# Routed expert phase: slot count reduced by one, expert numbers kept in registers across pipeline steps on the tensor engine, and activation work reordered on the scalar engine

A Trainium2 kernel in raw Bass, reviewed for correctness before it was run.

## The reference

~~~python
import numpy as np
import jax
import jax.numpy as jnp
def _softmax(x, axis=-1):
    return jax.nn.softmax(x, axis=axis)
def _gelu(x):
    return jax.nn.gelu(x, approximate=True)
def _silu(x):
    return jax.nn.silu(x)
def _sigmoid(x):
    return jax.nn.sigmoid(x)
def _layernorm(x, axis=-1, eps=1e-05):
    m = jnp.mean(x, axis=axis, keepdims=True)
    v = jnp.var(x, axis=axis, keepdims=True)
    return (x - m) / jnp.sqrt(v + eps)
def _scatter_add(tgt, idx, src, axis=0):
    return tgt.at[idx].add(src)
def _segment_sum(src, seg, n):
    return jax.ops.segment_sum(src, seg, n)
kernel_name = 'mk_vit_tower_d1_tok_img768_r4_baa32f'
def setup_inputs(seed: int=0):
    np.random.seed(seed)
    _w = jnp.asarray
    def _rec_inputs():
        import jax
        import jax.numpy as jnp
        _rk = jax.random.key(seed)
        x = -0.000356955 + 1 * jax.random.normal(jax.random.fold_in(_rk, 1), (128, 3, 64, 64), jnp.float32)
        return x
    x = _rec_inputs()
    def _L0_tok_setup():
        import jax, jax.numpy as jnp
        import numpy as np
        PATCH = 16
        EMBED = 192
        IN_DIM = PATCH * PATCH * 3
        def extract_patches(x, p):
            B, C, H, Wd = x.shape
            h, w = (H // p, Wd // p)
            xr = x.reshape(B, C, h, p, w, p)
            xr = xr.transpose(0, 2, 4, 3, 5, 1)
            return xr.reshape(B, h * w, p * p * C)
        key = jax.random.key(seed)
        kx, kw, kb = jax.random.split(key, 3)
        x = jax.random.normal(kx, (128, 3, 224, 224), dtype=jnp.float32)
        bound = 1.0 / np.sqrt(IN_DIM)
        W = jax.random.uniform(kw, (EMBED, IN_DIM), jnp.float32, -bound, bound)
        b = jax.random.uniform(kb, (EMBED,), jnp.float32, -bound, bound)
        return {'x': x, 'W': W, 'b': b}
    _L0_tok_all = _L0_tok_setup()
    _L0_tok_in = {k: v for k, v in _L0_tok_all.items() if k in ('W', 'b')}
    del _L0_tok_all
    def _L0_attn_setup():
        import jax, jax.numpy as jnp
        import numpy as np
        N_HEAD = 12
        def _rotate_half(x):
            x_even = x[..., ::2]
            x_odd = x[..., 1::2]
            return jnp.stack((-x_odd, x_even), axis=-1).reshape(x.shape)
        def _rope_tables(T, D, dtype):
            inv_freq = 1.0 / 10000.0 ** (jnp.arange(0, D, 2, dtype=jnp.float32) / D)
            freqs = jnp.arange(T, dtype=jnp.float32)[:, None] * inv_freq[None, :]
            cos = jnp.repeat(jnp.cos(freqs), 2, axis=-1).astype(dtype)
            sin = jnp.repeat(jnp.sin(freqs), 2, axis=-1).astype(dtype)
            return (cos, sin)
        key = jax.random.key(seed)
        ks = jax.random.split(key, 5)
        B, T, C = (8, 256, 192)
        return {'x': jax.random.normal(ks[0], (B, T, C), dtype=jnp.float32), 'W_attn': jax.random.normal(ks[1], (C, 3 * C), dtype=jnp.float32) * C ** (-0.5), 'b_attn': jax.random.normal(ks[2], (3 * C,), dtype=jnp.float32) * 0.02, 'W_proj': jax.random.normal(ks[3], (C, C), dtype=jnp.float32) * C ** (-0.5), 'b_proj': jax.random.normal(ks[4], (C,), dtype=jnp.float32) * 0.02}
    _L0_attn_all = _L0_attn_setup()
    _L0_attn_in = {k: v for k, v in _L0_attn_all.items() if k in ('W_attn', 'b_attn', 'W_proj', 'b_proj')}
    del _L0_attn_all
    def _L0_ffn_setup():
        import jax, jax.numpy as jnp
        import numpy as np
        E = 16
        K = 4
        H = 192
        I = 384
        LIMIT = 7.0
        ALPHA = 1.702
        EPS = 1e-05
        def rmsnorm(x, scale):
            xf = x.astype(jnp.float32)
            inv = jax.lax.rsqrt(jnp.mean(xf * xf, axis=-1, keepdims=True) + EPS)
            return (xf * inv).astype(x.dtype) * scale
        def swiglu(x, limit=LIMIT, alpha=ALPHA):
            x_glu = x[..., ::2]
            x_lin = x[..., 1::2]
            x_glu = jnp.minimum(x_glu, limit)
            x_lin = jnp.clip(x_lin, -limit, limit)
            return x_glu * jax.nn.sigmoid(alpha * x_glu) * (x_lin + 1.0)
        key = jax.random.key(seed)
        ks = jax.random.split(key, 7)
        s = 0.02
        return {'x': jax.random.normal(ks[0], (2, 256, H), dtype=jnp.float32), 'norm_scale': jnp.ones((H,), dtype=jnp.float32), 'gate_w': jax.random.normal(ks[1], (E, H), dtype=jnp.float32) * s, 'gate_b': jnp.zeros((E,), dtype=jnp.float32), 'mlp1_w': jax.random.normal(ks[2], (E, 2 * I, H), dtype=jnp.float32) * s, 'mlp1_b': jax.random.normal(ks[3], (E, 2 * I), dtype=jnp.float32) * s, 'mlp2_w': jax.random.normal(ks[4], (E, H, I), dtype=jnp.float32) * s, 'mlp2_b': jax.random.normal(ks[5], (E, H), dtype=jnp.float32) * s}
    _L0_ffn_all = _L0_ffn_setup()
    _L0_ffn_in = {k: v for k, v in _L0_ffn_all.items() if k in ('norm_scale', 'gate_w', 'gate_b', 'mlp1_w', 'mlp1_b', 'mlp2_w', 'mlp2_b')}
    del _L0_ffn_all
    return {'x': x, 'L0_tok_W': _L0_tok_in['W'], 'L0_tok_b': _L0_tok_in['b'], 'L0_attn_W_attn': _L0_attn_in['W_attn'], 'L0_attn_b_attn': _L0_attn_in['b_attn'], 'L0_attn_W_proj': _L0_attn_in['W_proj'], 'L0_attn_b_proj': _L0_attn_in['b_proj'], 'L0_ffn_norm_scale': _L0_ffn_in['norm_scale'], 'L0_ffn_gate_w': _L0_ffn_in['gate_w'], 'L0_ffn_gate_b': _L0_ffn_in['gate_b'], 'L0_ffn_mlp1_w': _L0_ffn_in['mlp1_w'], 'L0_ffn_mlp1_b': _L0_ffn_in['mlp1_b'], 'L0_ffn_mlp2_w': _L0_ffn_in['mlp2_w'], 'L0_ffn_mlp2_b': _L0_ffn_in['mlp2_b']}
def reference(x, L0_tok_W, L0_tok_b, L0_attn_W_attn, L0_attn_b_attn, L0_attn_W_proj, L0_attn_b_proj, L0_ffn_norm_scale, L0_ffn_gate_w, L0_ffn_gate_b, L0_ffn_mlp1_w, L0_ffn_mlp1_b, L0_ffn_mlp2_w, L0_ffn_mlp2_b):
    import jax
    import jax.numpy as jnp
    def _L0_tok_ref(x, W, b):
        import jax, jax.numpy as jnp
        import numpy as np
        PATCH = 16
        EMBED = 192
        IN_DIM = PATCH * PATCH * 3
        def extract_patches(x, p):
            B, C, H, Wd = x.shape
            h, w = (H // p, Wd // p)
            xr = x.reshape(B, C, h, p, w, p)
            xr = xr.transpose(0, 2, 4, 3, 5, 1)
            return xr.reshape(B, h * w, p * p * C)
        patches = extract_patches(x, PATCH)
        return jnp.einsum('bnd,ed->bne', patches, W) + b
    def _L0_attn_ref(x, W_attn, b_attn, W_proj, b_proj):
        import jax, jax.numpy as jnp
        import numpy as np
        N_HEAD = 12
        def _rotate_half(x):
            x_even = x[..., ::2]
            x_odd = x[..., 1::2]
            return jnp.stack((-x_odd, x_even), axis=-1).reshape(x.shape)
        def _rope_tables(T, D, dtype):
            inv_freq = 1.0 / 10000.0 ** (jnp.arange(0, D, 2, dtype=jnp.float32) / D)
            freqs = jnp.arange(T, dtype=jnp.float32)[:, None] * inv_freq[None, :]
            cos = jnp.repeat(jnp.cos(freqs), 2, axis=-1).astype(dtype)
            sin = jnp.repeat(jnp.sin(freqs), 2, axis=-1).astype(dtype)
            return (cos, sin)
        B, T, C = x.shape
        H = N_HEAD
        D = C // H
        qkv = x @ W_attn + b_attn
        q, k, v = jnp.split(qkv, 3, axis=-1)
        q = q.reshape(B, T, H, D).transpose(0, 2, 1, 3)
        k = k.reshape(B, T, H, D).transpose(0, 2, 1, 3)
        v = v.reshape(B, T, H, D).transpose(0, 2, 1, 3)
        cos, sin = _rope_tables(T, D, x.dtype)
        q = q * cos + _rotate_half(q) * sin
        k = k * cos + _rotate_half(k) * sin
        att = jnp.einsum('bhqd,bhkd->bhqk', q, k) * D ** (-0.5)
        causal = jnp.tril(jnp.ones((T, T), dtype=bool))
        att = jnp.where(causal, att, -jnp.inf)
        att = jax.nn.softmax(att, axis=-1)
        y = jnp.einsum('bhqk,bhkd->bhqd', att, v)
        y = y.transpose(0, 2, 1, 3).reshape(B, T, C)
        return y @ W_proj + b_proj
    def _L0_ffn_ref(x, norm_scale, gate_w, gate_b, mlp1_w, mlp1_b, mlp2_w, mlp2_b):
        import jax, jax.numpy as jnp
        import numpy as np
        E = 16
        K = 4
        H = 192
        I = 384
        LIMIT = 7.0
        ALPHA = 1.702
        EPS = 1e-05
        def rmsnorm(x, scale):
            xf = x.astype(jnp.float32)
            inv = jax.lax.rsqrt(jnp.mean(xf * xf, axis=-1, keepdims=True) + EPS)
            return (xf * inv).astype(x.dtype) * scale
        def swiglu(x, limit=LIMIT, alpha=ALPHA):
            x_glu = x[..., ::2]
            x_lin = x[..., 1::2]
            x_glu = jnp.minimum(x_glu, limit)
            x_lin = jnp.clip(x_lin, -limit, limit)
            return x_glu * jax.nn.sigmoid(alpha * x_glu) * (x_lin + 1.0)
        B, T, _ = x.shape
        t = rmsnorm(x, norm_scale)
        g = jnp.einsum('bth,eh->bte', t, gate_w) + gate_b
        top_vals, top_idx = jax.lax.top_k(g, K)
        route_w = jax.nn.softmax(top_vals, axis=-1)
        t_flat = t.reshape(B * T, H)
        idx_flat = top_idx.reshape(B * T, K)
        w_flat = route_w.reshape(B * T, K)
        onehot = jax.nn.one_hot(idx_flat, E, dtype=t_flat.dtype)
        comb = jnp.einsum('nke,nk->ne', onehot, w_flat)
        h = jnp.einsum('nh,ech->nec', t_flat, mlp1_w) + mlp1_b
        a = swiglu(h)
        y = jnp.einsum('nec,ehc->neh', a, mlp2_w) + mlp2_b
        out_flat = jnp.einsum('neh,ne->nh', y, comb)
        return x + out_flat.reshape(B, T, H)
    h = _L0_tok_ref(x, L0_tok_W, L0_tok_b)
    h = h + _L0_attn_ref(_layernorm(h, axis=-1), L0_attn_W_attn, L0_attn_b_attn, L0_attn_W_proj, L0_attn_b_proj)
    h = h + _L0_ffn_ref(_layernorm(h, axis=-1), L0_ffn_norm_scale, L0_ffn_gate_w, L0_ffn_gate_b, L0_ffn_mlp1_w, L0_ffn_mlp1_b, L0_ffn_mlp2_w, L0_ffn_mlp2_b)
    return h
_drawn_inputs = setup_inputs
def setup_inputs(seed=0):
    import zlib
    import numpy as np
    out = dict(_drawn_inputs(seed))
    spreads = {'L0_ffn_norm_scale': (1.0, 0.6), 'L0_ffn_gate_b': (0.0, 0.755)}
    factors = {'L0_ffn_gate_w': 3.59,
     'L0_ffn_mlp1_w': 3.26,
     'L0_ffn_mlp1_b': 8.0,
     'L0_ffn_mlp2_w': 3.166,
     'L0_ffn_mlp2_b': 8.0}
    for name, (base, spread) in spreads.items():
        noise = np.random.default_rng([zlib.crc32(name.encode()), seed]).standard_normal(out[name].shape)
        drawn = base * np.exp(spread * noise) if base else spread * noise
        out[name] = jnp.asarray(drawn.astype(out[name].dtype))
    for name, factor in factors.items():
        out[name] = (out[name] * factor).astype(out[name].dtype)
    return out
~~~

## The kernel before

This version passed the check below.

Parts that the change does not touch are left out, as marked.

~~~python
from contextlib import ExitStack
import numpy as np
import concourse.bass as bass
from concourse import mybir
ALU = mybir.AluOpType
ACT = mybir.ActivationFunctionType
AX_X = mybir.AxisListType.X
F32 = mybir.dt.float32
BF16 = mybir.dt.bfloat16
I32 = mybir.dt.int32
U32 = mybir.dt.uint32
P = 128
TOKENS = 2048
TILES = TOKENS // P
SEQ = 16
IMGS = P // SEQ
DIM = 192
HALF = DIM // 2
PATCH = 768
PCH = PATCH // P
HEADS, HD = 12, 16
HH = HEADS // 2
EXPERTS, TOPK = 16, 4
INNER = 384
ICH = INNER // P
EPS = 1e-5
LIMIT, ALPHA = 7.0, 1.702
NEG = -1e30
REGION = TOKENS + P
SPARE = EXPERTS * REGION
SLOTS = TOKENS * TOPK // P + EXPERTS
ROW = 212
W_AT, ID_AT = DIM, DIM + EXPERTS
TABLE_STEPS = 12
GROUP = 32
YCH = HEADS // (P // GROUP)
V_N = DIM + HD
STAGES = 7
R_STAGES = 3
C_COLS = {}
_at = 0
for _name, _n in (("ident", P), ("cos", HD), ("sin", HD), ("head", HH), ("image", IMGS), ("causal", SEQ),
                  ("expert", EXPERTS), ("region", EXPERTS), ("grow", EXPERTS), ("tile", 1), ("pad", 1),
                  ("before", P), ("token", TILES)):
    C_COLS[_name] = (_at, _at + _n)
    _at += _n
C_N = _at
def shape_constants():
    c = np.zeros((P, C_N), np.float32)
    def put(name, value):
        a, b = C_COLS[name]
        c[:, a:b] = value
    p = np.arange(P)
    inv = (1.0 / np.float32(10000.0) ** (np.arange(0, HD, 2, dtype=np.float32) / np.float32(HD))).astype(np.float32)
    angle = ((p % SEQ).astype(np.float32)[:, None] * inv[None, :]).astype(np.float32)
    put("ident", np.eye(P))
    put("cos", np.repeat(np.cos(angle), 2, axis=1))
    put("sin", np.repeat(np.sin(angle), 2, axis=1) * np.tile([-1.0, 1.0], HD // 2))
    put("head", (p[:, None] // HD) == np.arange(HH)[None, :])
    put("image", (p[:, None] // SEQ) == np.arange(IMGS)[None, :])
    put("causal", np.where(np.arange(SEQ)[None, :] > (p % SEQ)[:, None], NEG, 0.0))
    put("expert", np.arange(EXPERTS)[None, :])
    put("region", np.arange(EXPERTS)[None, :] * REGION)
    put("grow", REGION)
    put("tile", p[:, None])
    put("pad", TOKENS + p[:, None])
    put("before", p[:, None] < p[None, :])
    put("token", p[:, None] + P * np.arange(TILES)[None, :])
    return c
def build(nc, x, consts, w_tok, b_tok, w_qkv, b_qkv, w_proj, nscale, w_gate, b_gate,
          w1, b1, w2, b2, out):
    routed = nc.dram_tensor("routed_rows", (SPARE + P, ROW), F32, kind="Internal").ap()
    with ExitStack() as ctx:
        def sb(name, shape, dt=F32):
            return ctx.enter_context(nc.sbuf_tensor(name, shape, dt))
        def bank(name):
            return ctx.enter_context(nc.psum_tensor(name, [P, 512], F32))
        def sem(name):
            return ctx.enter_context(nc.semaphore(name))
        banks = [bank(f"bank{i}") for i in range(8)]
        cst = sb("cst", [P, C_N])
        def const(name, rows=P):
            a, b = C_COLS[name]
            return cst[0:rows, a:b]
        ident = const("ident")
        w1_sb = sb("w1_sb", [HALF + 1, 2, EXPERTS, 2 * INNER])
        w2_sb = sb("w2_sb", [P, EXPERTS, ICH, DIM])
        wtok_sb = sb("wtok_sb", [P, PCH, DIM])
        wqkv_sb = sb("wqkv_sb", [HALF + 1, 2, 3 * DIM])
        wproj_sb = sb("wproj_sb", [P, YCH, DIM])
        wgate_sb = sb("wgate_sb", [HALF + 1, 2, EXPERTS])
        b2_sb = sb("b2_sb", [EXPERTS, DIM])
        btok_bc = sb("btok_bc", [P, DIM])
        nscale_bc = sb("nscale_bc", [P, DIM])
        power = sb("power", [P, 1])
        ones_bf = sb("ones_bf", [P, P], BF16)
        before_bf = sb("before_bf", [P, P], BF16)
        token_i = sb("token_i", [P, TILES], I32)
        pad_row = sb("pad_row", [P, ROW])
        h0 = sb("h0", [P, TILES, DIM])
        base = h0
        v_sb = sb("v_sb", [P, 2, 2 * DIM])
        x_sb = [sb(f"x_sb{i}", [P, PCH, P]) for i in range(2)]
        stats1, mv1, ve1, rstd1 = sb("stats1", [P, 6]), sb("mv1", [P, 2]), sb("ve1", [P, 1]), sb("rstd1", [P, 1])
        xn = sb("xn", [P, DIM])
        xnT = sb("xnT", [HALF + 1, 2, P])
        rope_c, rope_s = sb("rope_c", [P, 2 * DIM]), sb("rope_s", [P, 2 * DIM])
        qk = sb("qk", [P, 2 * DIM])
        kT = sb("kT", [HALF, 2, P])
        q_spread_all = sb("q_spread", [P, 2, IMGS, HH * SEQ])
        q_spread = q_spread_all[0:HALF]
        sc1, sc2, prob, probn = (sb(n, [HALF, 2 * IMGS, SEQ]) for n in ("sc1", "sc2", "prob", "probn"))
        rmax, rsum, rinv = (sb(n, [HALF, 2 * IMGS]) for n in ("rmax", "rsum", "rinv"))
        p_spread = sb("p_spread", [P, HEADS, P])
        yT = sb("yT", [P, YCH, P])
        h1 = sb("h1", [P, DIM])
# ... lines 117 to 120 left out
        tT = sb("tT", [HALF + 1, 2, P])
        top_v, top_i, top_f = sb("top_v", [P, 8]), sb("top_i", [P, 8], U32), sb("top_f", [P, TOPK])
        top_d, top_e, top_w = sb("top_d", [P, TOPK]), sb("top_e", [P, TOPK]), sb("top_w", [P, TOPK])
        esum, einv = sb("esum", [P, 1]), sb("einv", [P, 1])
        onehot = sb("onehot", [P, TOPK, EXPERTS])
        onehot_w = sb("onehot_w", [P, TOPK, EXPERTS])
        onehot_r = sb("onehot_r", [P, TOPK, EXPERTS])
        comb = sb("comb", [P, EXPERTS])
        combT = sb("combT", [EXPERTS, P])
        chosen = sb("chosen", [P, EXPERTS], BF16)
        chosen_before = sb("chosen_before", [P, EXPERTS], BF16)
        place = sb("place", [P, EXPERTS])
        row_f = sb("row_f", [P, TOPK])
        row_i = sb("row_i", [P, TOPK], I32)
        cnt = sb("cnt", [P, EXPERTS])
        cnt_i, cnt_i2 = sb("cnt_i", [P, EXPERTS], I32), sb("cnt_i2", [P, EXPERTS], I32)
# ... lines 137 to 139 left out
        of_tile = sb("of_tile", [P, 4])
        table_i = sb("table_i", [1, 2, SLOTS], I32)
        ones_f = sb("ones_f", [P, EXPERTS])
        NX = 4
        rows = [wtok_sb[:].rearrange("p c d -> p (c d)")[:, ROW * i:ROW * (i + 1)] for i in range(NX)]
        rT = [wqkv_sb[:, i, 0:2 * P].rearrange("p (c t) -> p c t", c=2) for i in range(2)]
        row_w, row_id = sb("row_w", [P, NX]), sb("row_id", [P, NX], I32)
        glu, sig = ([q_spread_all[:, i, 4 * b:4 * b + 4, :].rearrange("p a d -> p (a d)")
                     for b in range(2)] for i in range(2))
        lin = [v_sb[:, b, 0:INNER] for b in range(2)]
        act_sb = [p_spread[:, ICH * b:ICH * (b + 1), :].rearrange("p c t -> p (c t)") for b in range(2)]
        aT = [p_spread[:, HEADS // 2 + ICH * b:HEADS // 2 + ICH * (b + 1), :] for b in range(2)]
        y_out = [x_sb[b // 2][:, 2 * (b % 2):2 * (b % 2) + 2, :].rearrange("p c t -> p (c t)")[:, 0:DIM]
                 for b in range(NX)]
        ps_e, ps_p = banks[0][:, 0:DIM], banks[0][:, DIM:2 * DIM]
        ps_cT = banks[0][0:EXPERTS, 2 * DIM:2 * DIM + P]
# ... lines 156 to 165 left out
        ps_s = banks[7][0:HALF, 0:2 * IMGS * SEQ].rearrange("p (c k) -> p c k", k=SEQ)
        ps_tab = banks[3][0:1, 0:2 * SLOTS]
        ps_glu, ps_lin = [banks[0], banks[1]], [banks[2], banks[3]]
        ps_rT, ps_aT, ps_yo = turned(4, 0), [banks[5], banks[6]], banks[7][:, 0:DIM]
        consts_in, wtok_in, wqkv_in, wsmall_in = sem("consts_in"), sem("wtok_in"), sem("wqkv_in"), sem("wsmall_in")
# ... lines 171 to 183 left out
        counted, table_step, fill_ready, table_turned, table_ready, pads_out = (
            sem(n) for n in ("counted", "table_step", "fill_ready", "table_turned", "table_ready", "pads_out"))
        rows_in = [sem(f"rows_in{i}") for i in range(NX)]
        r_names = ("rows_turned rT_ready glu_done lin_done glu_ready sig_ready lin_ready gl_ready act_ready "
                   "act_turned aT_ready experts_done y_out_ready noted added").split()
        r = {n: sem("r_" + n) for n in r_names}
        def wait(eng, semaphore, count):
            if not (isinstance(count, int) and count <= 0):
                eng.wait_ge(semaphore, count)
        def alone(eng):
            eng.nop(nofuse=True)
        def pipeline(eng, stages, tiles, step, unroll):
            first = -(-(stages - 1) // unroll) * unroll
            last = first + (tiles - first) // unroll * unroll
            def written_out(n):
                step(lambda k: n - k if 0 <= n - k < tiles else None,
                     lambda k, back=0: min(max(n - back - k + 1, 0), tiles), n)
            for n in range(first):
                written_out(n)
            with eng.Fori(first, last - unroll + 1, unroll) as n0:
                for u in range(unroll):
                    step(lambda k: n0 + (u - k), lambda k, back=0: n0 + (u - k + 1 - back), u)
            for n in range(last, tiles + stages - 1):
                written_out(n)
        block = ctx.enter_context(nc.Block())
        @block.sync
        def _(sp):
# ... lines 211 to 245 left out
            sp.dma_start(routed[SPARE:SPARE + P, :], pad_row[:]).then_inc(pads_out, 16)
            sp.dma_start(out[TOKENS:TOKENS + P, :], pad_row[:, 0:DIM]).then_inc(dump_out, 16)
            with sp.Fori(TILES - 8, TILES) as t:
                store_base(t)
# ... lines 250 to 253 left out
            sp.wait_ge(pads_out, 16 * (EXPERTS + 1))
            sp.wait_ge(s["scattered"], 16 * TOPK * TILES)
            sp.wait_ge(table_ready, 1)
            def load_rows(j, buf):
                wait(sp, r["rows_turned"], j - NX + 1)
                alone(sp)
                wait(sp, r["noted"], 2 * (j - NX + 1))
                alone(sp)
                at = sp.value_load(table_i[0:1, 1, bass.ds(j, 1)], min_val=0, max_val=SPARE)
                sp.dma_start(rows[buf], routed[bass.ds(at, P), :]).then_inc(rows_in[buf], 16)
            for j in range(NX):
                load_rows(j, j)
            with sp.Fori(NX, SLOTS - NX + 1, NX) as j0:
                for u in range(NX):
                    load_rows(j0 + u, u)
            sp.wait_ge(r["added"], 16 * SLOTS)
            sp.wait_ge(base_out, 16 * TILES)
        @block.tensor
        def _(pe):
# ... lines 273 to 336 left out
            def step(tile, seen, n):
# ... lines 338 to 341 left out
                if tile(0) is not None:
                    t = tile(0)
                    bank_free(("h0_ready", seen(0, 1)), ("combT_ready", seen(6, 1)), ("h1_ready", seen(4, 1)))
                    embed(t, par, 16 * (t // 2 + 1) if isinstance(t, int) else (t - par) * 8 + 16)
                if isinstance(tile(0), int) and tile(0) == 0:
                    pe.wait_ge(consts_in, 16)
                    pe.wait_ge(wqkv_in, 32)
                    pe.wait_ge(wsmall_in, 16 * 6)
                    pe.wait_ge(setup_pool, 3)
                    pe.wait_ge(setup_act, 2)
                    pe.wait_ge(setup_dve, 2)
                if tile(2) is not None:
                    bank_free(("q_spread_ready", seen(2, 1)), ("base_full", seen(6, 1)))
                    turn_halves(tile(2), ps_qT, qk[:, 0:DIM], "qk_ready", "q_turned")
                    bank_free(("kT_ready", seen(2, 1)), ("top_i_ready", seen(5, 1)))
                    turn_halves(tile(2), ps_kT, qk[:, DIM:2 * DIM], "qk_ready", "k_turned")
                if tile(3) is not None:
                    bank_free(("p_spread_ready", seen(3, 1)))
                    turn_probs(tile(3))
                if tile(4) is not None:
                    bank_free(("h1_ready", seen(4, 1)), ("combT_ready", seen(6, 1)), ("h0_ready", seen(0)))
                    project(tile(4))
                if tile(6) is not None:
                    bank_free(("place_ready", seen(6, 1)), ("yT_ready", seen(3, 1)))
                    rank(tile(6))
                if tile(5) is not None:
                    bank_free(("tT_ready", seen(5, 1)), ("xnT_ready", seen(1)))
                    turn_halves(tile(5), ps_tT, packet[(n - 5) % 2], "packet_ready", "packet_turned")
                if tile(1) is not None:
                    bank_free(("rope_s_ready", seen(1, 1)))
                    qk_product(tile(1))
                if tile(6) is not None:
                    bank_free(("combT_ready", seen(6, 1)), ("h0_ready", seen(0)), ("h1_ready", seen(4)))
                    turn_weights(tile(6))
                if tile(5) is not None:
                    bank_free(("top_i_ready", seen(5, 1)), ("kT_ready", seen(2)))
                    gate(tile(5))
                if tile(2) is not None:
                    bank_free(("sc1_ready", seen(2, 1)), ("v_ready", seen(1, 1)))
                    scores(tile(2))
                if tile(6) is not None:
                    bank_free(("base_full", seen(6, 1)), ("q_spread_ready", seen(2)))
                    experts_bias(tile(6))
                if tile(3) is not None:
                    bank_free(("yT_ready", seen(3, 1)), ("place_ready", seen(6)))
                    values(tile(3), (n - 3) % 2)
                if tile(1) is not None:
                    bank_free(("v_ready", seen(1, 1)), ("sc1_ready", seen(2)))
                    v_product(tile(1))
            pipeline(pe, STAGES, TILES, step, 2)
            pe.wait_ge(s["chosen_before_ready"], TILES + 1)
            mm(ps_cnt, ones_bf[:], chosen_before[:], start=True, stop=True).then_inc(counted, 1)
            pe.wait_ge(s["base_full"], TILES)
            pe.wait_ge(table_step, TABLE_STEPS)
            for i in range(2):
                last = mm(ps_tab[:, i * SLOTS:(i + 1) * SLOTS], of_tile[0:SLOTS, i:i + 1], ident[0:SLOTS, 0:SLOTS],
                          start=True, stop=True)
            last.then_inc(table_turned, 1)
            pe.wait_ge(table_ready, 1)
            pe.wait_ge(setup_dve, 4)
            pe.wait_ge(experts_in, 16 * 3 * EXPERTS)
            pe.wait_ge(s["base_full"], TILES)
            pe.wait_ge(s["row_i_ready"], TILES)
            def turn_rows(j, buf, count):
                pe.wait_ge(rows_in[buf], count)
                wait(pe, r["rT_ready"], j)
                for c in range(2):
                    last = turn(ps_rT[:, c, :], rows[buf][:, c * HALF:(c + 1) * HALF], ident)
                last.then_inc(r["rows_turned"], 1)
            def first_layer(j, buf, expert, part, dst, free, done):
                wait(pe, r[free], j - 1)
                a = part * INNER
                for c, k in ((0, HALF), (1, HALF + 1)):
                    last = mm(dst[buf % 2][:, 0:INNER], rT[buf % 2][0:k, c, :],
                              w1_sb[0:k, c, bass.ds(expert, 1), a:a + INNER].rearrange("p a f -> p (a f)"),
                              start=(c == 0), stop=(c == 1))
                last.then_inc(r[done], 1)
            def turn_act(j, buf):
                pe.wait_ge(r["act_ready"], j + 1)
                wait(pe, r["aT_ready"], j - 1)
                for c in range(ICH):
                    last = turn(ps_aT[buf % 2][:, c * P:(c + 1) * P], act_sb[buf % 2][:, c * P:(c + 1) * P], ident)
                last.then_inc(r["act_turned"], 1)
            def second_layer(j, buf, expert):
                pe.wait_ge(r["aT_ready"], j + 1)
                wait(pe, r["y_out_ready"], j)
                for c in range(ICH):
                    last = mm(ps_yo, aT[buf % 2][:, c, :],
                              w2_sb[:, bass.ds(expert, 1), c, :].rearrange("p a f -> p (a f)"),
                              start=(c == 0), stop=(c == ICH - 1))
                last.then_inc(r["experts_done"], 1)
            def expert_of(j):
                return pe.value_load(table_i[0:1, 0, bass.ds(j, 1)], min_val=0, max_val=EXPERTS - 1)
            def r_step(tile, seen, n):
                b0, b1_, b2_ = n % NX, (n - 1) % NX, (n - 2) % NX
                e1 = expert_of(tile(1)) if tile(1) is not None else None
                if tile(1) is not None:
                    pe.wait_ge(r["rT_ready"], tile(1) + 1)
                    first_layer(tile(1), b1_, e1, 0, ps_glu, "glu_ready", "glu_done")
                if tile(2) is not None:
                    turn_act(tile(2), b2_)
                if tile(0) is not None:
                    j = tile(0)
                    turn_rows(j, b0, 16 * (j // NX + 1) if isinstance(j, int) else (j - b0) * 4 + 16)
                if tile(1) is not None:
                    first_layer(tile(1), b1_, e1, 1, ps_lin, "lin_ready", "lin_done")
                if tile(2) is not None:
                    second_layer(tile(2), b2_, expert_of(tile(2)))
            pipeline(pe, R_STAGES, SLOTS, r_step, NX)
        @block.scalar
        def _(act):
            def copy(dst, src):
                return nc.scalar.activation(dst, src, ACT.Copy)
            for tile_T in (xnT, tT):
                act.wait_ge(setup_pool, 1)
                copy(tile_T[HALF:HALF + 1, 1, :], ones_bf[HALF:HALF + 1, :]).then_inc(setup_act, 1)
            def move(t, dst, src, done, free, ready):
                act.wait_ge(s[done], t + 1)
                wait(act, s[free], t)
                copy(dst, src).then_inc(s[ready], 1)
            def spread_queries(t):
                act.wait_ge(s["q_turned"], t + 1)
                wait(act, s["scores_done"], t)
                for h in range(HH):
                    last = nc.scalar.activation(
                        q_spread[:, :, :, h * SEQ:(h + 1) * SEQ], ps_qT.rearrange("p c (i q) -> p c i q", q=SEQ),
                        ACT.Copy, scale=const("head", HALF)[:, h:h + 1])
                last.then_inc(s["q_spread_ready"], 1)
            def spread_probs(t):
                act.wait_ge(s["p_turned"], t + 1)
                wait(act, s["pv_done"], t)
                for i in range(IMGS):
                    last = nc.scalar.activation(
                        p_spread[:, :, i * SEQ:(i + 1) * SEQ], ps_pT.rearrange("p (h q) -> p h q", q=SEQ),
                        ACT.Copy, scale=const("image")[:, i:i + 1])
                last.then_inc(s["p_spread_ready"], 1)
            def step(tile, seen, n):
                if tile(1) is not None:
                    move(tile(1), xnT[0:HALF], ps_xT, "xn_turned", "v_done", "xnT_ready")
                if tile(2) is not None:
                    spread_queries(tile(2))
                if tile(5) is not None:
                    move(tile(5), tT[0:HALF], ps_tT, "packet_turned", "gated", "tT_ready")
                if tile(2) is not None:
                    move(tile(2), kT[:], ps_kT, "k_turned", "scores_done", "kT_ready")
                if tile(3) is not None:
                    spread_probs(tile(3))
                if tile(6) is not None:
                    move(tile(6), combT[:], ps_cT, "comb_turned", "b2_done", "combT_ready")
                if tile(4) is not None:
                    t = tile(4)
                    act.wait_ge(s["x2_ready"], t + 1)
                    wait(act, s["msq_ready"], t)
                    nc.scalar.activation(x2sq[:], x2[:], ACT.Square, accum_out=ssq[:]).then_inc(s["ssq_ready"], 1)
                if tile(2) is not None:
                    t = tile(2)
                    act.wait_ge(s["sc2_ready"], t + 1)
                    wait(act, s["probn_ready"], t)
                    wait(act, s["rsum_ready"], t)
                    nc.scalar.activation(prob[:], sc2[:], ACT.Exp).then_inc(s["prob_ready"], 1)
                if tile(5) is not None:
                    t = tile(5)
                    act.wait_ge(s["top_d_ready"], t + 1)
                    wait(act, s["top_w_ready"], t)
                    nc.scalar.activation(top_e[:], top_d[:], ACT.Exp, accum_out=esum[:]).then_inc(s["top_e_ready"], 1)
                if tile(3) is not None:
                    move(tile(3), yT[:], ps_yT, "pv_done", "proj_done", "yT_ready")
                if tile(1) is not None:
                    t = tile(1)
                    act.wait_ge(s["v_done"], t + 1)
                    wait(act, s["pv_done"], t - 1)
                    copy(v_sb[:, (n - 1) % 2, 0:DIM], ps_v).then_inc(s["v_ready"], 1)
            pipeline(act, STAGES, TILES, step, 2)
            def r_step(tile, seen, n):
                if tile(1) is not None:
                    j, b = tile(1), (n - 1) % 2
                    act.wait_ge(r["glu_ready"], j + 1)
                    wait(act, r["act_ready"], j - 1)
                    nc.scalar.activation(sig[b], glu[b], ACT.Sigmoid, scale=ALPHA).then_inc(r["sig_ready"], 1)
                if tile(2) is not None:
                    j, b = tile(2), n % 2
                    act.wait_ge(r["act_turned"], j + 1)
                    wait(act, r["experts_done"], j - 1)
                    copy(aT[b].rearrange("p c t -> p (c t)"), ps_aT[b][:, 0:INNER]).then_inc(r["aT_ready"], 1)
                if tile(0) is not None:
                    j, b = tile(0), n % 2
                    act.wait_ge(r["rows_turned"], j + 1)
                    wait(act, r["lin_done"], j - 1)
                    copy(rT[b][0:HALF], ps_rT).then_inc(r["rT_ready"], 1)
            pipeline(act, R_STAGES, SLOTS, r_step, NX)
        @block.vector
        def _(dve):
            V = nc.vector
            V.memset(chosen_before[:], 0.0).then_inc(s["chosen_before_ready"], 1)
            dve.wait_ge(consts_in, 16)
            V.tensor_copy(before_bf[:], const("before")).then_inc(setup_dve, 1)
            V.tensor_copy(token_i[:], const("token")).then_inc(setup_dve, 1)
            dve.wait_ge(setup_pool, 2)
            V.tensor_copy(pad_row[:, ID_AT:ID_AT + 1].bitcast(I32), const("pad")).then_inc(pad_done, 1)
            dve.wait_ge(setup_pool, 3)
            dve.wait_ge(wsmall_in, 16 * 6)
            def embed_norm(t):
                dve.wait_ge(s["embedded"], t + 1)
                ht = h0[:, bass.ds(t, 1), :].rearrange("p a d -> p (a d)")
                V.tensor_tensor(ht, ps_e, btok_bc[:], ALU.add).then_inc(s["h0_ready"], 1)
                dve.wait_ge(s["h0_ready"], t + 1)
                alone(dve)
                V.bn_stats(stats1[:], ht).then_inc(s["stats1_ready"], 1)
                dve.wait_ge(s["stats1_ready"], t + 1)
                alone(dve)
                V.bn_aggr(mv1[:], stats1[:]).then_inc(s["mv1_ready"], 1)
            def norm(t):
                ht = h0[:, bass.ds(t, 1), :].rearrange("p a d -> p (a d)")
                dve.wait_ge(s["rstd1_ready"], t + 1)
                wait(dve, s["xn_turned"], t)
                V.tensor_scalar(xn[:], ht, mv1[:, 0:1], rstd1[:], ALU.subtract, ALU.mult).then_inc(s["xn_ready"], 1)
            def rope(t):
                dve.wait_ge(s["qk_done"], t + 1)
                view = ps_qk.rearrange("p (h f u) -> p h f u", h=2 * HEADS, u=2)
                cos = const("cos").unsqueeze(1).to_broadcast([P, 2 * HEADS, HD])
                sin = const("sin").rearrange("p (f u) -> p f u", u=2).unsqueeze(1).to_broadcast(
                    [P, 2 * HEADS, HD // 2, 2])
                V.tensor_tensor(rope_c[:].rearrange("p (h d) -> p h d", d=HD),
                                ps_qk.rearrange("p (h d) -> p h d", d=HD), cos, ALU.mult
                                ).then_inc(s["rope_c_ready"], 1)
                V.tensor_tensor(rope_s[:].rearrange("p (h f u) -> p h f u", h=2 * HEADS, u=2),
                                view[:, :, :, ::-1], sin, ALU.mult).then_inc(s["rope_s_ready"], 1)
                dve.wait_ge(s["rope_s_ready"], t + 1)
                wait(dve, s["k_turned"], t)
                V.tensor_tensor(qk[:], rope_c[:], rope_s[:], ALU.add).then_inc(s["qk_ready"], 1)
            def softmax_top(t):
                dve.wait_ge(s["scores_done"], t + 1)
                causal = const("causal", HALF).unsqueeze(1).to_broadcast([HALF, 2 * IMGS, SEQ])
                V.scalar_tensor_tensor(sc1[:], ps_s, HD ** -0.5, causal, ALU.mult, ALU.add
                                       ).then_inc(s["sc1_ready"], 1)
                dve.wait_ge(s["sc1_ready"], t + 1)
                V.tensor_reduce(rmax[:], sc1[:], AX_X, ALU.max).then_inc(s["rmax_ready"], 1)
                dve.wait_ge(s["rmax_ready"], t + 1)
                wait(dve, s["prob_ready"], t)
                V.tensor_tensor(sc2[:], sc1[:], rmax[:].unsqueeze(2).to_broadcast([HALF, 2 * IMGS, SEQ]),
                                ALU.subtract).then_inc(s["sc2_ready"], 1)
            def softmax_sum(t):
                dve.wait_ge(s["prob_ready"], t + 1)
                V.tensor_reduce(rsum[:], prob[:], AX_X, ALU.add).then_inc(s["rsum_ready"], 1)
                dve.wait_ge(s["rsum_ready"], t + 1)
                wait(dve, s["probn_ready"], t)
                V.reciprocal(rinv[:], rsum[:]).then_inc(s["rinv_ready"], 1)
            def attn_out(t):
                dve.wait_ge(s["proj_done"], t + 1)
                wait(dve, s["base_ready"], t)
                ht = h0[:, bass.ds(t, 1), :].rearrange("p a d -> p (a d)")
                V.tensor_tensor(h1[:], ps_p, ht, ALU.add).then_inc(s["h1_ready"], 1)
                dve.wait_ge(s["h1_ready"], t + 1)
                alone(dve)
                V.bn_stats(stats2[:], h1[:]).then_inc(s["stats2_ready"], 1)
                dve.wait_ge(s["stats2_ready"], t + 1)
                alone(dve)
                V.bn_aggr(mv2[:], stats2[:]).then_inc(s["mv2_ready"], 1)
            def norm2(t):
                dve.wait_ge(s["rstd2_ready"], t + 1)
                wait(dve, s["ssq_ready"], t)
                V.tensor_scalar(x2[:], h1[:], mv2[:, 0:1], rstd2[:], ALU.subtract, ALU.mult
                                ).then_inc(s["x2_ready"], 1)
            def make_packet(t, buf):
                dve.wait_ge(s["rms_ready"], t + 1)
                dve.wait_ge(s["x2_ready"], t + 1)
                wait(dve, s["scattered"], 16 * TOPK * (t - 1))
                V.scalar_tensor_tensor(packet[buf][:, 0:DIM], x2[:], rms[:], nscale_bc[:], ALU.mult, ALU.mult
                                       ).then_inc(s["packet_ready"], 1)
            def top_experts(t):
                dve.wait_ge(s["gated"], t + 1)
                alone(dve)
                V.max(top_v[:], ps_g).then_inc(s["top_v_ready"], 1)
                dve.wait_ge(s["top_v_ready"], t + 1)
                alone(dve)
                V.max_index(top_i[:], top_v[:], ps_g).then_inc(s["top_i_ready"], 1)
                wait(dve, s["top_e_ready"], t)
                V.tensor_scalar(top_d[:], top_v[:, 0:TOPK], top_v[:, 0:1], None, ALU.subtract
                                ).then_inc(s["top_d_ready"], 1)
                dve.wait_ge(s["top_i_ready"], t + 1)
                V.tensor_copy(top_f[:], top_i[:, 0:TOPK]).then_inc(s["top_f_ready"], 1)
            def weigh_experts(t, buf):
                pke = [P, TOPK, EXPERTS]
                dve.wait_ge(s["top_f_ready"], t + 1)
                V.tensor_tensor(onehot[:], const("expert").unsqueeze(1).to_broadcast(pke),
# ... lines 627 to 648 left out
            def place_rows(t):
                pke = [P, TOPK, EXPERTS]
                dve.wait_ge(s["ranked"], t + 1)
                V.tensor_tensor(place[:], ps_r, const("region"), ALU.add).then_inc(s["place_ready"], 1)
# ... lines 653 to 659 left out
                dve.wait_ge(s["row_f_ready"], t + 1)
                wait(dve, s["scattered"], 16 * TOPK * t)
                V.tensor_copy(row_i[:], row_f[:]).then_inc(s["row_i_ready"], 1)
            def add_bias(t):
# ... lines 664 to 719 left out
            def r_step(tile, seen, n):
                if tile(1) is not None:
                    j, b = tile(1), (n - 1) % 2
                    dve.wait_ge(r["glu_done"], j + 1)
                    wait(dve, r["sig_ready"], j - 1)
                    V.tensor_scalar(glu[b], ps_glu[b][:, 0:INNER], LIMIT, None, ALU.min
                                    ).then_inc(r["glu_ready"], 1)
                    dve.wait_ge(r["lin_done"], j + 1)
                    V.tensor_scalar(lin[b], ps_lin[b][:, 0:INNER], LIMIT, -LIMIT, ALU.min, ALU.max
                                    ).then_inc(r["lin_ready"], 1)
                    dve.wait_ge(r["lin_ready"], j + 1)
                    V.scalar_tensor_tensor(lin[b], lin[b], 1.0, glu[b], ALU.add, ALU.mult
                                           ).then_inc(r["gl_ready"], 1)
                    dve.wait_ge(r["gl_ready"], j + 1)
                    dve.wait_ge(r["sig_ready"], j + 1)
                    wait(dve, r["act_turned"], j - 1)
                    V.tensor_tensor(act_sb[b], lin[b], sig[b], ALU.mult).then_inc(r["act_ready"], 1)
                if tile(2) is not None:
                    j, b = tile(2), (n - 2) % NX
                    dve.wait_ge(r["experts_done"], j + 1)
                    wait(dve, r["added"], 16 * (j - NX + 2))
                    dve.wait_ge(r["noted"], 2 * (j + 1))
                    V.tensor_scalar(y_out[b], ps_yo, row_w[:, b:b + 1], None, ALU.mult
                                    ).then_inc(r["y_out_ready"], 1)
            pipeline(dve, R_STAGES, SLOTS, r_step, NX)
        @block.gpsimd
        def _(pool):
            G = nc.gpsimd
# ... lines 748 to 755 left out
            pool.wait_ge(setup_pool, 3)
            def inverse_root(t, var, scale, ready, tmp, tmp_ready, dst, free, dst_ready):
                pool.wait_ge(s[ready], t + 1)
                alone(pool)
                G.tensor_scalar(tmp[:], var, scale, EPS, ALU.mult, ALU.add).then_inc(s[tmp_ready], 1)
                pool.wait_ge(s[tmp_ready], t + 1)
                wait(pool, s[free], t)
                G.tensor_tensor(dst[:], tmp[:], power[:], ALU.pow).then_inc(s[dst_ready], 1)
            def scatter(t, buf):
# ... lines 765 to 767 left out
                alone(pool)
                for k in range(TOPK):
                    G.indirect_dma_start(out=routed, out_offset=bass.IndirectOffsetOnAxis(ap=row_i[:, k:k + 1].bitcast(U32), axis=0),
                                         in_=packet[buf][:], in_offset=None).then_inc(s["scattered"], 16)
# ... lines 772 to 799 left out
            def r_step(tile, seen, n):
                if tile(1) is not None:
                    j, b = tile(1), (n - 1) % NX
                    e = pool.value_load(table_i[0:1, 0, bass.ds(j, 1)], min_val=0, max_val=EXPERTS - 1)
                    pool.wait_ge(rows_in[b], 16 * (j // NX + 1) if isinstance(j, int) else (j - b) * 4 + 16)
                    wait(pool, r["added"], 16 * (j - NX + 1))
                    alone(pool)
                    G.tensor_copy(row_w[:, b:b + 1], rows[b][:, bass.ds(e + W_AT, 1)]).then_inc(r["noted"], 1)
                    G.tensor_copy(row_id[:, b:b + 1], rows[b][:, ID_AT:ID_AT + 1].bitcast(I32)
                                  ).then_inc(r["noted"], 1)
                if tile(2) is not None:
                    j, b = tile(2), (n - 2) % NX
                    pool.wait_ge(r["y_out_ready"], j + 1)
                    wait(pool, r["added"], 16 * j)
                    alone(pool)
                    G.indirect_dma_start(out=out, out_offset=bass.IndirectOffsetOnAxis(
                        ap=row_id[:, b:b + 1].bitcast(U32), axis=0),
                        in_=y_out[b], in_offset=None, compute_op=ALU.add).then_inc(r["added"], 16)
            pipeline(pool, R_STAGES, SLOTS, r_step, NX)
def kernel(x, L0_tok_W, L0_tok_b, L0_attn_W_attn, L0_attn_b_attn, L0_attn_W_proj, L0_attn_b_proj,
           L0_ffn_norm_scale, L0_ffn_gate_w, L0_ffn_gate_b, L0_ffn_mlp1_w, L0_ffn_mlp1_b, L0_ffn_mlp2_w,
# ... lines 821 to 856 left out
    args = [nc.dram_tensor(n, a.shape, F32, kind="ExternalInput").ap() for n, a in arrays.items()]
    out = nc.dram_tensor("out_rows", (TOKENS + P, DIM), F32, kind="ExternalOutput").ap()
    build(nc, *args, out)
    result = run_bass_kernel_spmd(nc, [arrays], core_ids=[0])
    return result.results[0]["out_rows"][:TOKENS].reshape(TILES * IMGS, SEQ, DIM)
~~~

## The change

The routed phase runs one slot fewer, because 8192 routed rows over 16 experts can fill at most 64 + 15 tiles of 128. The tensor engine reads the slots' expert numbers into `held`, mostly ahead of their use, and takes them from there where it can instead of reading the table right before each product. The scalar engine does the two PSUM evacuations that the tensor engine waits for before it does the sigmoid.

~~~diff
--- before.py
+++ after.py
@@ -27,9 +27,9 @@
 LIMIT, ALPHA = 7.0, 1.702
 NEG = -1e30
 REGION = TOKENS + P
 SPARE = EXPERTS * REGION
-SLOTS = TOKENS * TOPK // P + EXPERTS
+SLOTS = TOKENS * TOPK // P + EXPERTS - 1
 ROW = 212
 W_AT, ID_AT = DIM, DIM + EXPERTS
 TABLE_STEPS = 12
 GROUP = 32
@@ -431,23 +431,30 @@
                               start=(c == 0), stop=(c == ICH - 1))
                 last.then_inc(r["experts_done"], 1)
             def expert_of(j):
                 return pe.value_load(table_i[0:1, 0, bass.ds(j, 1)], min_val=0, max_val=EXPERTS - 1)
+            held = {}
             def r_step(tile, seen, n):
                 b0, b1_, b2_ = n % NX, (n - 1) % NX, (n - 2) % NX
-                e1 = expert_of(tile(1)) if tile(1) is not None else None
+                if n == 0 and not isinstance(tile(0), int) or NX <= n and isinstance(tile(R_STAGES - 1), int):
+                    held.clear()
+                for back in (1, 2):
+                    if tile(back) is not None and n - back not in held:
+                        held[n - back] = expert_of(tile(back))
                 if tile(1) is not None:
                     pe.wait_ge(r["rT_ready"], tile(1) + 1)
-                    first_layer(tile(1), b1_, e1, 0, ps_glu, "glu_ready", "glu_done")
+                    first_layer(tile(1), b1_, held[n - 1], 0, ps_glu, "glu_ready", "glu_done")
                 if tile(2) is not None:
                     turn_act(tile(2), b2_)
                 if tile(0) is not None:
                     j = tile(0)
                     turn_rows(j, b0, 16 * (j // NX + 1) if isinstance(j, int) else (j - b0) * 4 + 16)
                 if tile(1) is not None:
-                    first_layer(tile(1), b1_, e1, 1, ps_lin, "lin_ready", "lin_done")
-                if tile(2) is not None:
-                    second_layer(tile(2), b2_, expert_of(tile(2)))
+                    first_layer(tile(1), b1_, held[n - 1], 1, ps_lin, "lin_ready", "lin_done")
+                if tile(0) is not None and (isinstance(tile(0), int) or n < NX - 1):
+                    held[n] = expert_of(tile(0))
+                if tile(2) is not None:
+                    second_layer(tile(2), b2_, held[n - 2])
             pipeline(pe, R_STAGES, SLOTS, r_step, NX)
         @block.scalar
         def _(act):
             def copy(dst, src):
@@ -512,13 +519,8 @@
                     wait(act, s["pv_done"], t - 1)
                     copy(v_sb[:, (n - 1) % 2, 0:DIM], ps_v).then_inc(s["v_ready"], 1)
             pipeline(act, STAGES, TILES, step, 2)
             def r_step(tile, seen, n):
-                if tile(1) is not None:
-                    j, b = tile(1), (n - 1) % 2
-                    act.wait_ge(r["glu_ready"], j + 1)
-                    wait(act, r["act_ready"], j - 1)
-                    nc.scalar.activation(sig[b], glu[b], ACT.Sigmoid, scale=ALPHA).then_inc(r["sig_ready"], 1)
                 if tile(2) is not None:
                     j, b = tile(2), n % 2
                     act.wait_ge(r["act_turned"], j + 1)
                     wait(act, r["experts_done"], j - 1)
@@ -527,8 +529,13 @@
                     j, b = tile(0), n % 2
                     act.wait_ge(r["rows_turned"], j + 1)
                     wait(act, r["lin_done"], j - 1)
                     copy(rT[b][0:HALF], ps_rT).then_inc(r["rT_ready"], 1)
+                if tile(1) is not None:
+                    j, b = tile(1), (n - 1) % 2
+                    act.wait_ge(r["glu_ready"], j + 1)
+                    wait(act, r["act_ready"], j - 1)
+                    nc.scalar.activation(sig[b], glu[b], ACT.Sigmoid, scale=ALPHA).then_inc(r["sig_ready"], 1)
             pipeline(act, R_STAGES, SLOTS, r_step, NX)
         @block.vector
         def _(dve):
             V = nc.vector
~~~

## The check

The check is the build for the chip, then a run in the instruction-level simulator with its race detector on. The run must end, and the outputs must be finite and agree with the reference within bounds. The ways it can end:

A. it passes
B. a data race: two accesses to the same memory (SBUF, PSUM or DRAM) that nothing orders, a PSUM bank conflict among them
C. a semaphore race: a wait that different increments can meet, or an increment or clear that is not ordered with a wait and can change what the wait sees
D. deadlock or hang: instructions wait on each other for ever, whether the build finds the cycle, the simulator stops, or the run times out
E. NaN or inf turns up in an output or on the way
F. wrong values: finite, but they differ from the reference by more than the check allows
G. a read of memory that was never written or still holds another tile's data, or an access out of bounds
H. the build refuses the kernel: no space, an operand or instruction that the hardware rules do not allow, or a check of the builder such as low-precision accumulation
I. the chip stops the program with an error

## The review, before the run

**Slot bound.** The sum of ceil(c_e/128) with sum c_e = 8192 over 16 experts is at most floor((8192 + 16·127)/128) = 79. So `SLOTS` = 79 holds every row. `of_tile[0:SLOTS]`, `ident[0:SLOTS, 0:SLOTS]`, `ps_tab` (158 columns) and `table_i` all shrink consistently. The new number is no longer a multiple of `NX` = 4, so every loop over slots needs a tail.

**`pipeline` with 79 tiles.** `first` = 4 and `last` = 4 + 75//4·4 = 76. `Fori(4, 73, 4)` covers n = 4..75, and the Python tail covers n = 76..80. PE, ACT, DVE and Pool therefore process slots 0..78. The tail is handled.

**Row loads on `sync` (least trusted place).** These do not go through `pipeline`. The code is `for j in range(NX): load_rows(j, j)`, then `with sp.Fori(NX, SLOTS - NX + 1, NX) as j0` with four loads per trip, then directly `sp.wait_ge(r["added"], 16 * SLOTS)`.
- With 80 slots the loop was `Fori(4, 77, 4)`: j0 = 4..76, loading slots up to 79.
- With 79 slots it is `Fori(4, 76, 4)`. The end is exclusive, as `Fori(TILES - 8, TILES)` and `pipeline` both use it. The last j0 is 72, so the last slot loaded is 75.
- Slots 76, 77 and 78 are never loaded, and no tail follows the loop.

**Counts.** `rows_in[0]` gets loads j = 0, 4, ..., 72, which is 19 loads or 304. PE at n = 76 calls `turn_rows(76, 0, 16 * (76 // 4 + 1))`, which waits for 320. Nothing else increments that semaphore.
- PE stops there, after `first_layer(75, ...)` for glu and `turn_act(74)`.
- ACT finishes aT for 74, then waits for `rows_turned` ≥ 77 for ever.
- DVE has no `sig_ready` for slot 75, because the sigmoid now follows that copy.
- `second_layer(74)` never runs, so Pool stops at `y_out_ready` ≥ 75.
- `added` ends at 16·74 = 1184, while `sync` waits for 16·79 = 1264.

All five engines stand still. This happens whatever the routing data, since the loop bounds are static.

**`held` registers.** In the prologue, n = 0..3 fill keys 0..3. At u = 0 of the loop body `held` is cleared, and keys -1 and -2 are read from `n0 - 1` and `n0 - 2`. Keys 0, 1 and 2 are filled at u = 0..2, and u = 3 uses keys 2 and 1. No value crosses the back edge. In the tail, tile(2) is an int at every n ≥ 76, so `held` is cleared and reread each step. The keys always match the slots. At most five values live in the loop body, so register space is a small risk.

**ACT reorder.** aT(n-2) needs `act_turned` from PE step n, which needs `act_ready`(n-2), whose sigmoid ran in ACT step n-1. rT(n) needs `rows_turned`(n), which PE issues before it needs anything from ACT's step n. The sigmoid of n-1 needs `glu_ready`, which within that step depends only on PE's glu product; its other waits are for work of earlier steps. There is no cycle.

**Reuse.** `rT[b]` is guarded by `lin_done` ≥ j-1, `sig[b]` by `act_ready` ≥ j-1, `aT[b]` by `experts_done` ≥ j-1, and `ps_rT` by `rT_ready` ≥ j. The reorder moves none of these guards. No new race or PSUM bank conflict is visible.

**Row buffers.** `load_rows` still waits for `rows_turned` and `noted` at j-3, so a buffer is free before it is refilled.

**Numerics.** Operands and operations are unchanged. No wrong result gets a chance to be compared, because the run does not end.

Chances: A 3%, B 1%, C 1%, D 91%, E 0%, F 1%, G 1%, H 2%, I 0%.

Forecast: D.

## The result

The version deadlocked.

~~~text
DeadlockException: Deadlock detected!
simulate(): machine quiescent with 7 timeline(s) still parked — deadlock:
  core 0 I-1845: parked on SemWait { wait: SyncWait { sync_type: semaphore, id: 189, ant_name: Some("rows_in0"), wait_mode: sem_ge_imm, wait_value: Some(320), wait_reg: None }, receive_overhead_ns: 12 }
  core 0 I-2654: parked on SemWait { wait: SyncWait { sync_type: semaphore, id: 193, ant_name: Some("r_rows_turned"), wait_mode: sem_ge_imm, wait_value: Some(77), wait_reg: None }, receive_overhead_ns: 4 }
  core 0 I-3606: parked on SemWait { wait: SyncWait { sync_type: semaphore, id: 196, ant_name: Some("r_lin_done"), wait_mode: sem_ge_imm, wait_value: Some(76), wait_reg: None }, receive_overhead_ns: 7 }
  core 0 I-3608: parked on DeviceAcquire { device: Engine { engine: DVE, component: WAIT_STAGE }, role: OTHER, parts: DeviceParts { mask: 65535, mode: 0 } }
  core 0 I-3611: parked on DeviceAcquire { device: Engine { engine: DVE, component: WAIT_STAGE }, role: OTHER, parts: DeviceParts { mask: 65535, mode: 0 } }
  core 0 I-4268: parked on SemWait { wait: SyncWait { sync_type: semaphore, id: 205, ant_name: Some("r_y_out_ready"), wait_mode: sem_ge_imm, wait_value: Some(75), wait_reg: None }, receive_overhead_ns: 8 }
  core 0 I-436: parked on SemWait { wait: SyncWait { sync_type: semaphore, id: 207, ant_name: Some("r_added"), wait_mode: sem_ge_imm, wait_value: Some(1264), wait_reg: None }, receive_overhead_ns: 0 }
  The program has branches, so an instruction said to be still to come may never run.
  Core 0: PE is stuck at I-1845 (EventSemaphore, just before kernel.py:409): rows_in0 (Sem189) is 304 and must be >= 320. Everything found on this core that adds to it has run; SP I-350 (DMACopy, kernel.py:263) is the last in program order.
  Core 0: PL is stuck at I-4268 (EventSemaphore, just before kernel.py:822): r_y_out_ready (Sem205) is 74 and must be >= 75. DVE I-3616 (TensorScalarPtr, kernel.py:749) would add 1, but comes 5 instructions after I-3606, where DVE is stuck; 4 more instructions would add to it.
  Core 0: DVE is stuck at I-3606 (TensorScalarPtr, kernel.py:735): r_lin_done (Sem196) is 75 and must be >= 76. PE I-1862 (Matmult, kernel.py:415) would add 1, but comes 6 instructions after I-1845, where PE is stuck; 3 more instructions would add to it.
  Core 0: SP is stuck at I-436 (EventSemaphore, just after kernel.py:263): r_added (Sem207) is 1184 and must be >= 1264. PL I-4271 (DMACopy, kernel.py:822) would add 16, but comes 2 instructions after I-4268, where PL is stuck; 4 more instructions would add to it.
[cut]
~~~

## The repair

A later version passed the same check. Against the failing version:

~~~diff
--- before.py
+++ after.py
@@ -260,18 +260,20 @@
                 wait(sp, r["noted"], 2 * (j - NX + 1))
                 alone(sp)
                 at = sp.value_load(table_i[0:1, 1, bass.ds(j, 1)], min_val=0, max_val=SPARE)
                 sp.dma_start(rows[buf], routed[bass.ds(at, P), :]).then_inc(rows_in[buf], 16)
             for j in range(NX):
                 load_rows(j, j)
             with sp.Fori(NX, SLOTS - NX + 1, NX) as j0:
                 for u in range(NX):
                     load_rows(j0 + u, u)
+            for j in range(SLOTS // NX * NX, SLOTS):
+                load_rows(j, j % NX)
             sp.wait_ge(r["added"], 16 * SLOTS)
             sp.wait_ge(base_out, 16 * TILES)
         @block.tensor
         def _(pe):
             mm, turn = nc.tensor.matmul, nc.tensor.transpose
             def bank_free(*owed):
                 for name, count in owed:
                     wait(pe, s[name], count)
             def embed(t, buf, loads):
@@ -429,19 +431,19 @@
                     last = mm(ps_yo, aT[buf % 2][:, c, :],
                               w2_sb[:, bass.ds(expert, 1), c, :].rearrange("p a f -> p (a f)"),
                               start=(c == 0), stop=(c == ICH - 1))
                 last.then_inc(r["experts_done"], 1)
             def expert_of(j):
                 return pe.value_load(table_i[0:1, 0, bass.ds(j, 1)], min_val=0, max_val=EXPERTS - 1)
             held = {}
             def r_step(tile, seen, n):
                 b0, b1_, b2_ = n % NX, (n - 1) % NX, (n - 2) % NX
-                if n == 0 and not isinstance(tile(0), int) or NX <= n and isinstance(tile(R_STAGES - 1), int):
+                if n == 0:
                     held.clear()
                 for back in (1, 2):
                     if tile(back) is not None and n - back not in held:
                         held[n - back] = expert_of(tile(back))
                 if tile(1) is not None:
                     pe.wait_ge(r["rT_ready"], tile(1) + 1)
                     first_layer(tile(1), b1_, held[n - 1], 0, ps_glu, "glu_ready", "glu_done")
                 if tile(2) is not None:
                     turn_act(tile(2), b2_)
~~~

## Which parts matter

Each of these was run through the same check:

- only the part of the repair at lines 269 to 269 (from `sp.wait_ge(r["added"], 16 * SLOTS)`) of the failing version: passed the check
- only the part of the repair at lines 438 to 438 (from `if n == 0 and not isinstance(tile(0), int) or NX <= n and isinstance(t`) of the failing version: deadlocked, as before

## Why

**The lines.** The change sets `SLOTS = TOKENS * TOPK // P + EXPERTS - 1`, which is 64 + 16 - 1 = 79. The `sync` engine loads rows with `for j in range(NX)`, then `with sp.Fori(NX, SLOTS - NX + 1, NX) as j0:`, four loads per trip, with no load after the loop. That form covers every slot only when `SLOTS` is a multiple of `NX` = 4.

- With 80 slots the loop is `Fori(4, 77, 4)`. The last trip has j0 = 76 and loads slots 76 to 79.
- With 79 slots the loop is `Fori(4, 76, 4)`. The last trip has j0 = 72 and loads slots 72 to 75. Slots 76, 77 and 78 are never loaded.

The consumers run through `pipeline`, whose Python tail does handle 79, so they expect all 79 slots.

**How the message comes about.** Buffer 0 receives slots 0, 4, ..., 72. That is 19 loads, and 19 · 16 = 304. In its tail step n = 76, PE calls `turn_rows(76, 0, 16 * (76 // 4 + 1))`, which waits for 320. The tool prints exactly this: "rows_in0 (Sem189) is 304 and must be >= 320. Everything found on this core that adds to it has run". The value 304 also shows that the loop's end is exclusive.

The other stops follow from code order:

- PE, in step 76, has issued the glu product of slot 75 and `turn_act(74)`. The lin product of slot 75 and `second_layer` of slot 74 come after `turn_rows`.
- DVE, in step 76, passes the glu part of slot 75 and then waits for `lin_done` ≥ 76. The value is 75, because the 76th increment lies behind PE's stop.
- DVE's write of `y_out` for slot 74 comes after that wait, so `y_out_ready` stays at 74. Pool needs 75.
- ACT, in step 76, copies `aT` for slot 74 and then waits for `rows_turned` ≥ 77, which PE would raise at the end of `turn_rows(76)`.
- Pool has issued 74 accumulating DMAs, so `added` is 16 · 74 = 1184.
- SP stands past its last load, at `sp.wait_ge(r["added"], 16 * SLOTS)`, which is 1264.

SP waits on Pool, Pool on DVE, DVE on PE, and PE on loads that only SP could issue. SP has no load left in its program, so this is a missing producer. Reordering the waits would not help.

**The repair.** The lines that remove the fault are `for j in range(SLOTS // NX * NX, SLOTS):` and `load_rows(j, j % NX)`. They load slots 76, 77 and 78 into buffers 0, 1 and 2. `rows_in0` then reaches 20 · 16 = 320. `load_rows` keeps its own waits on `rows_turned` and `noted`, so buffer reuse stays guarded. This part alone passed the check. It supplies the missing data and so cures the fault; it does not merely silence a wait.

The other part, `if n == 0:` before `held.clear()`, has nothing to do with the deadlock: alone, it deadlocked as before. The old condition cleared `held` on every tail step, which cost repeated table reads but kept each key with its slot. The passing run with that condition in place supports this.

The scalar engine's new order and the `held` scheme were both present in the version that passed, so neither causes the fault. Going back to 80 slots would also make the loads complete, but that was not run together with the other changes.

**Not settled.** The tool text is cut, and the printed part does not name ACT. That the waiter on `r_rows_turned` ≥ 77 is ACT follows from the code, where ACT's `rows_turned` wait in step 76 has that value.

## On a chip

The chip would hang too: the three loads are not in the program, so PE's wait on `rows_in0` can never be met, whatever the timing or the data. This rests on the code's counts and on the Trainium skill's page on debugging hangs, which names unsatisfiable semaphore waits as a cause of hangs; no chip run is shown.

## The review in hindsight

The review was right, in letter and in cause. It noted that 79 is not a multiple of `NX`, saw that the `sync` loads "do not go through `pipeline`", and counted the trips: "The last j0 is 72, so the last slot loaded is 75." The values it derived, 304 against 320 and 1184 against 1264, are the ones the tool prints.

One link is true but is not what stops DVE. The review says "DVE has no `sig_ready` for slot 75, because the sigmoid now follows that copy". In the vector engine's `r_step`, `dve.wait_ge(r["lin_done"], j + 1)` stands before the `sig_ready` wait, and PE issues the lin product of slot 75 only after `turn_rows(76)`. DVE therefore stops at `lin_done` ≥ 76, as the tool reports. Read as the reason for DVE's stop, the sentence gives the scalar reorder a part it does not have: the `lin_done` wait would stop DVE under either order.

## What to carry to other kernels

When a trip count changes, find every loop that uses it, on every engine, and check it against that loop's unroll factor. A loop written as `Fori(NX, SLOTS - NX + 1, NX)` without a tail silently drops the remainder once the count stops being a multiple of the step. Count the producer's increments for the last slot against the consumer's wait, per buffer: a shared helper with a tail on the consumer side says nothing about a hand-written loop on the producer side.
